# A change to a kernel

A Trainium2 kernel in raw Bass. Each change is traced through the code before it is run; then its result is given, and at the end why.

## The inputs

From the reference program:

~~~python
kernel_name = 'mk_gnn_resnorm_d4_gnn_r64_590b6a'
~~~

The reference program's inputs, by name, type and shape:

~~~text
x: float32 [50000, 256]
src: int32 [25000]
dst: int32 [25000]
edge_type_16: int32 [25000]
edge_type_24: int32 [25000]
edge_weight: float32 [25000]
L0_gnn_W: float32 [256, 512]
L0_gnn_gamma: float32 [256]
L0_gnn_beta: float32 [256]
L1_gnn_W1: float32 [16, 64, 4, 4]
L1_gnn_root1: float32 [256, 256]
L1_gnn_bias1: float32 [256]
L1_gnn_W2: float32 [16, 64, 4, 4]
L1_gnn_root2: float32 [256, 256]
L1_gnn_bias2: float32 [256]
L2_gnn_relation_emb: float32 [24, 256]
L2_gnn_fc_w: float32 [256, 512]
L2_gnn_fc_b: float32 [256]
L3_gnn_W1: float32 [256, 256]
L3_gnn_b1: float32 [256]
L3_gnn_W2: float32 [256, 256]
L3_gnn_b2: float32 [256]
~~~

## The kernel

This version passes the check below. Parts that the changes do not touch are left out, as marked.

~~~python
from contextlib import ExitStack
import numpy as np
import concourse.bass as bass
from concourse import mybir
F32 = mybir.dt.float32
BF16 = mybir.dt.bfloat16
F16 = mybir.dt.float16
I32 = mybir.dt.int32
ALU = mybir.AluOpType
ACT = mybir.ActivationFunctionType
AX = mybir.AxisListType
P = 128
N_NODES, D, N_EDGES = 50000, 256, 25000
TILES = -(-N_NODES // P)
ROWS = TILES * P
RING = 8
HOP, OCT = 16, 8
# ... lines 18 to 21 left out
ITEM_CHUNKS = -(-(MAX_ITEMS + 3 * RING) // P)
ITEMS = ITEM_CHUNKS * P
R1, R2 = 16, 24
ROW = D + 2 * R2
# ... lines 26 to 28 left out
CHUNKS = -(-(N_EDGES // P + R1) // CHUNK_SLOTS) * CHUNK_SLOTS
MESSAGES = CHUNKS * P
EPS = 1e-5
FAR = 1 << 20
# ... lines 33 to 39 stand in the diff
        self.keep = sb(f"{name}_keep", [P, ITEMS], F32)
# ... lines 41 to 47 stand in the diff
                        for k in ("count", "end", "base", "seed", "int", "int2")}
class Relations:
    def __init__(self, sb):
        self.place = sb("rel_place", [EP, EC], I32)
        self.source = sb("rel_source", [EP, EC], I32)
        self.index = sb("rel_index", [P, CHUNKS], I32)
        self.kind = sb("rel_kind", [1, CHUNKS], I32)
class Phase:
    def __init__(self, nc, name):
        self.nc, self.name, self.sems, self.ctx = nc, name, [], ExitStack()
# ... lines 58 to 60 left out
    def sem(self, name):
        s = self.ctx.enter_context(self.nc.semaphore(f"{self.name}_{name}"))
        self.sems.append(s)
        return s
    def pool_dma_sem(self, name):
        return self.nc.alloc_semaphore(f"{self.name}_{name}")
    def sb(self, name, shape, dt):
        return self.ctx.enter_context(self.nc.sbuf_tensor(f"{self.name}_{name}", shape, dt))
    def ps(self, name, shape, dt=F32):
        return self.ctx.enter_context(self.nc.psum_tensor(f"{self.name}_ps_{name}", shape, dt))
# ... lines 71 to 80 left out
def move_tiles(sp, graph, s, tiles, source, result, target, later=(), lead=0):
    streams = [(tiles, source, s["in_x"], s[s["x_done"]], lead)] + list(later)
    leads = sorted({stream[4] for stream in streams})
    regs = {n: [sp.alloc_register(f"{s['name']}_row_{n}_{k}") for k in range(RING)] for n in ["store"] + leads}
    def rows_of(n, field, first_item):
        sp.load(regs[n], graph.table[0:1, field, bass.ds(first_item, RING)])
        return [sp.snap(r, min_val=0, max_val=ALL_ROWS - P) for r in regs[n]]
    def load(stream, row, slot, used=None):
        buffer, origin, loaded, done, _ = stream
        if used is not None:
            sp.wait_ge(done, used)
        sp.dma_start(buffer[:, slot, :], origin[bass.ds(row, P), :]).then_inc(loaded[slot], 16)
# ... lines 93 to 95 left out
    rows = rows_of("store", LOAD, 0)
# ... lines 97 to 100 left out
    for stream in streams:
        for ahead in range(0, stream[4], RING):
            rows = rows_of("store", LOAD, ahead + RING)
            for k in range(min(RING, stream[4] - ahead)):
                load(stream, rows[k], k, ahead + k + 1)
    with sp.Fori(0, groups) as g:
        rows = rows_of("store", STORE, g * RING)
# ... lines 108 to 121 left out
        sp.sem_inc(s["passed"], 1)
        for stream in streams:
            sp.wait_ge(stream[2][slot], (groups + 1 + (stream[4] - slot + RING - 1) // RING) * 16)
            sp.sem_inc(s["passed"], 1)
def gather_rows(pool, graph, s, index, gathered, source, extra=0, field=OTHER, count=N_NODES):
# ... lines 127 to 135 left out
    def gather(pair, slot):
        both = slice(slot, slot + 2)
# ... lines 138 to 140 left out
        pool.sem_inc(s["passed"], 1)
# ... lines 142 to 152 left out
            pool.sem_inc(s["passed"], 1)
# ... lines 154 to 156 left out
        pool.sem_inc(s["passed"], 1)
# ... lines 158 to 160 left out
        pool.sem_inc(s["passed"], 1)
def ring_sems(ph, x_done, g_done="g_done", residual=False):
    s = {k: ph.sem(k) for k in ("zeroed", "out_ready", "passed", "g_zeroed", "index_copied")}
    s["in_x"] = [ph.sem(f"in_x{k}") for k in range(RING)]
# ... lines 165 to 167 left out
        s["in_res"] = [ph.sem(f"in_res{k}") for k in range(RING)]
# ... lines 169 to 173 left out
        self.eng, self.sem, self.count = eng, sem, 0
    def step(self, instruction):
        self.count += 1
        instruction.then_inc(self.sem, 1)
        self.eng.wait_ge(self.sem, self.count)
# ... lines 179 to 192 left out
        self.before = sb("before", [P, P], BF16)
        self.not_before = sb("not_before", [P, P], BF16)
def make_constants(nc, c):
    with Phase(nc, "const") as ph:
        made, numbered, spared = ph.sem("made"), ph.sem("numbered"), ph.sem("spared")
        with nc.Block() as block:
            @block.vector
            def _(dve):
                chain = Chain(dve, spared)
                dve.wait_ge(numbered, 1)
                chain.step(dve.tensor_single_scalar(c.spare_i[:], c.spare_i[:], HOP - 1, op=ALU.bitwise_and))
                chain.step(dve.tensor_scalar(c.spare[:], c.spare_i[:], float(P), float(ROWS), ALU.mult, ALU.add))
            @block.gpsimd
            def _(pool):
                chain = Chain(pool, made)
                loose = dict(allow_small_or_imprecise_dtypes=True, channel_multiplier=0)
                pool.iota(c.iota16[:], [[1, TILES + 1]], 0, **loose)
                pool.iota(c.iota[:], [[1, TILES + 1]], 0, **loose)
                pool.iota(c.item_id[:], [[P, ITEM_CHUNKS]], 0, channel_multiplier=1,
                          allow_small_or_imprecise_dtypes=True)
                chain.step(pool.iota(c.spare_i[:], [[P, ITEM_CHUNKS]], 0, channel_multiplier=1))
                pool.sem_inc(numbered, 1)
                for t in (c.ident, c.ident_b, c.before, c.zeros_b, c.zero_row):
                    chain.step(pool.memset(t[:], 0.0))
                for t in (c.ones, c.ones_b, c.not_before, c.ones_row):
                    chain.step(pool.memset(t[:], 1.0))
                for t in (c.ident, c.ident_b):
                    chain.step(pool.affine_select(out=t[:], in_=t[:], compare_op=ALU.not_equal, fill=1.0, base=0,
                                                  pattern=[[-1, P]], channel_multiplier=1))
                chain.step(pool.affine_select(out=c.before[:], in_=c.before[:], compare_op=ALU.is_ge, fill=1.0,
                                              base=0, pattern=[[-1, P]], channel_multiplier=1))
                chain.step(pool.affine_select(out=c.not_before[:], in_=c.not_before[:], compare_op=ALU.is_ge,
                                              fill=0.0, base=0, pattern=[[-1, P]], channel_multiplier=1))
def sort_edges(nc, c, arrays, graphs, relations, item_records):
    src, dst, kind16, kind24, weight = arrays
    HALF = RING // 2
    with Phase(nc, "sort") as ph:
# ... lines 230 to 257 left out
        s_in, s_dve, s_keys = ph.sem("in"), ph.sem("dve"), ph.sem("keys")
# ... lines 259 to 263 left out
        s_out = [ph.pool_dma_sem(f"out{h}") for h in range(2)]
# ... lines 265 to 267 left out
        with nc.Block() as block:
# ... lines 269 to 279 left out
            def _(dve):
# ... lines 281 to 345 left out
                    chain.step(dve.tensor_tensor(b["base"][:], b["end"][:], b["count"][:], ALU.subtract))
# ... lines 347 to 349 left out
                with dve.Fori(0, EC // RING) as g:
                    for half in range(2):
                        step = g * 2 + half
                        for q in range(HALF):
# ... lines 354 to 356 left out
                            for o in range(2):
                                a = dve.snap(column + o * (EC + 1))
                                dve.wait_ge(s_rank, column * 2 + (o + 1))
                                dve.scalar_tensor_tensor(junk[0:EP, o, :], c.iota[0:EP, :], flat(bucket)[:, bass.ds(a, 1)],
                                                         rank[o][0:EP, :], ALU.is_equal, ALU.mult,
                                                         accum_out=rank_f[:, half, o, q:q + 1]).then_inc(s_read, 1)
# ... lines 363 to 413 left out
            def _(pool):
# ... lines 415 to 422 left out
                def scatter(step, half):
# ... lines 424 to 427 left out
                    for q in range(HALF):
                        for o in range(2):
                            pool.indirect_dma_start(item_records[o][:],
                                                    bass.IndirectOffsetOnAxis(ap=place[:, half, o, q:q + 1], axis=0),
                                                    slot_rec[:, half, o, q, :], None).then_inc(s_out[half], 16)
                def free(half, lap):
                    pool.wait_ge(s_out[half], lap * out_per_half)
# ... lines 435 to 444 left out
def make_items(nc, c, graphs, item_records, item_rows):
    with Phase(nc, "items") as ph:
        ints = ph.sb("ints", [P, 2, 3, ITEM_CHUNKS], I32)
        vals = ph.sb("vals", [P, 2, 4, ITEM_CHUNKS], F32)
        tile_id = ph.sb("tile_id", [P, 2, ITEM_CHUNKS], F32)
        base = ph.sb("base", [P, ITEM_CHUNKS], F32)
        end = ph.sb("end", [P, ITEM_CHUNKS], F32)
        tmp = ph.sb("tmp", [P, ITEM_CHUNKS], F32)
# ... lines 453 to 459 stand in the diff
            def _(dve):
                chain = Chain(dve, s_v)
                for o in range(2):
                    b = graphs[o].buckets
                    n = TILES
                    for q in range(ITEM_CHUNKS):
                        item = c.item_id[:, q:q + 1]
                        chain.step(dve.tensor_scalar(junk[:, 0:n], b["end"][:, 0:n], item, 0.0, ALU.is_le, ALU.add,
                                                     accum_out=tile_id[:, o, q:q + 1]))
                        for what, out in (("base", base), ("end", end)):
                            chain.step(dve.scalar_tensor_tensor(junk[:, 0:n], c.iota[:, 0:n], tile_id[:, o, q:q + 1],
                                                                b[what][:, 0:n], ALU.is_equal, ALU.mult,
                                                                accum_out=out[:, q:q + 1]))
# ... lines 473 to 476 left out
                    chain.step(dve.tensor_scalar(v[:, LAST, :], end[:], -1.0, 0.0, ALU.add, ALU.max))
                    chain.step(dve.tensor_tensor(tmp[:], end[:], c.item_id[:], ALU.subtract))
                    chain.step(dve.tensor_scalar(tmp[:], tmp[:], 1.0, None, ALU.is_equal))
                    chain.step(dve.tensor_tensor(tmp2[:], v[:, LOAD, :], c.spare[:], ALU.subtract))
                    chain.step(dve.tensor_tensor(tmp2[:], tmp2[:], tmp[:], ALU.mult))
                    chain.step(dve.tensor_tensor(v[:, STORE, :], tmp2[:], c.spare[:], ALU.add))
                    chain.step(dve.tensor_copy(ints[:, o, :, :], v[:, 0:3, :]))
                    chain.step(dve.tensor_scalar(gi[:, o:o + 1], b["end"][:, n - 1:n], float(RING - 1), None, ALU.add))
# ... lines 485 to 490 stand in the diff
                    sp.dma_start(graphs[o].meta[:], item_records[o].rearrange("(p i) f -> p i f", p=P)).then_inc(s_in, 16)
                sp.wait_ge(s_tab, 1)
                with nc.allow_non_contiguous_dma(reason="small tables turned once"):
                    for o in range(2):
                        rows_i, rows_f = item_rows[o]
                        for f in range(3):
                            sp.dma_start(rows_i[f].rearrange("(q p) -> p q", p=P), ints[:, o, f, :]).then_inc(s_out, 16)
                        sp.dma_start(rows_f.rearrange("(q p) -> p q", p=P), vals[:, o, KEEP, :]).then_inc(s_out, 16)
                sp.wait_ge(s_out, 128)
# ... lines 500 to 508 stand in the diff
def one_hot(dve, c, graph, out, item, weight, sem):
    dve.tensor_scalar(out, c.iota[:, 0:P], graph.meta[:, bass.ds(item, 1), NODE],
                      weight, ALU.is_equal, ALU.mult).then_inc(sem, 1)
class Pair:
    def __init__(self, group, n):
        self.number = group * PAIRS + n
        self.item = group * RING + 2 * n
        self.slot = 2 * n % RING
        self.lap = group + n // PAIRS
        self.both = slice(self.slot, self.slot + 2)
    def each(self):
        return [(self.item + q, self.slot + q) for q in range(2)]
    def wait(self, eng, sem):
        eng.wait_ge(sem, self.number + 1)
    def wait_items(self, eng, sem):
        eng.wait_ge(sem, self.item + 2)
def keep_busy(pe, c, spare, n):
    for _ in range(n):
# ... lines 527 to 530 left out
        for step, ahead in steps:
# ... lines 532 to 537 left out
class Norm:
    def __init__(self, ph, name, eps, slots=RING):
        self.sum, self.minus_mean, self.squares, self.sd, self.scale, self.bias = (
            ph.sb(f"{name}_{k}", [P, slots], F32) for k in ("sum", "minus_mean", "squares", "sd", "scale", "bias"))
# ... lines 542 to 545 left out
        self.eps = eps
# ... lines 547 to 549 left out
    def square(self, act, pair, values):
        pair.wait(act, self.centred)
        for q, (j, k) in enumerate(pair.each()):
            if self.junk_slots == 4 and q >= 4:
                act.wait_ge(self.squared, j - 3)
            act.activation(self.junk[:, k % self.junk_slots, :], values[:, k, :], ACT.Square, bias=self.minus_mean[:, k:k + 1],
                           accum_out=self.squares[:, k:k + 1]).then_inc(self.squared, 1)
    def spread(self, act, pair, values):
# ... lines 558 to 570 left out
        for _, k in pair.each():
# ... lines 572 to 575 left out
def mean_layer(nc, c, graph, w, gamma, beta, eps, x_in, x_out):
    with Phase(nc, "l0") as ph:
        x, gathered, agg_t, x_t, products, scaled, shifted, summed, result = (
# ... lines 579 to 582 left out
        ps_a = [ph.ps(f"a{k}", [P, 2 * D])[:, 0:D] for k in range(2)]
        ps_x = [ph.ps(f"x{k}", [P, 2 * D])[:, 0:D] for k in range(2)]
        ps_b = [ph.ps(f"b{k}", [P, 2 * D])[:, 0:D] for k in range(4)]
        s = ring_sems(ph, "summed", "a_done")
# ... lines 587 to 677 left out
def count_edges(nc, c, graphs, all_node_rows, relations, rel_source):
    HALF = RING // 2
    graph, node_rows = graphs[1], all_node_rows[1]
    with Phase(nc, "count") as ph:
# ... lines 682 to 687 left out
        hot_t = ph.sb("hot_t", [P, 2, RING, P], F32)
# ... lines 689 to 700 left out
        LISTS = 20
# ... lines 702 to 737 left out
                    sp.sem_inc(s["passed"], 1)
# ... lines 739 to 762 left out
                dve.sem_inc(s["passed"], 1)
# ... lines 764 to 769 left out
                    dve.sem_inc(s["passed"], 1)
                    dve.tensor_scalar(hot_t[:, h], row[:, h], c.item_id[:, 0:1], None, ALU.is_equal).then_inc(s["hot_t"], 1)
# ... lines 772 to 788 left out
                dve.tensor_scalar(graph.share[:], graph.share[:], 1.0, None, ALU.max).then_inc(s["chain"], 1)
# ... lines 790 to 834 left out
def message_phase(nc, c, relations, name, blocks, x_in, messages):
    with Phase(nc, name) as ph:
        R = CHUNK_RING
# ... lines 838 to 840 left out
        ps_x = [ph.ps(f"x{k}", [P, 2, D]) for k in range(2)]
        ps_m = [ph.ps(f"m{k}", [P, 2, D]) for k in range(2)]
        ps_spare = ph.ps("spare", [P, 2 * D])[:, 0:TILES + 1]
        s_wide, s_zeroed, s_turned, s_xt, s_product, s_message, s_out = (
            ph.sem(k) for k in ("wide", "zeroed", "turned", "xt", "product", "message", "out"))
        s_stored = [ph.sem(f"stored{k}") for k in range(R // 2)]
        s_passed = ph.sem("passed")
# ... lines 848 to 935 left out
def relation_layer(nc, c, graph, name, root, bias, eps, x_in, messages, x_out, residual=None, project=None):
# ... lines 937 to 940 left out
        res, summed = (None, None) if residual is None else (ph.sb(k, [P, RING, D], F32) for k in ("res", "summed"))
# ... lines 942 to 949 left out
        ps_x = [ph.ps(f"x{k}", [P, 2, D]) for k in range(2)]
# ... lines 951 to 956 left out
        norm = Norm(ph, "norm", eps) if residual is not None else None
# ... lines 958 to 1081 left out
        x, gathered, agg_t, x_t, mix_t, biased, leaky, summed, result = (
            ph.sb(k, [P, RING, D], F32) for k in ("x", "gathered", "agg_t", "x_t", "mix_t", "biased", "leaky", "summed",
                                                  "result"))
# ... lines 1085 to 1087 left out
        square_sum, length, guarded, inverse = (ph.sb(k, [P, RING], F32) for k in ("square_sum", "length", "guarded",
                                                                                   "inverse"))
        ps_a = [ph.ps(f"a{k}", [P, 2 * D])[:, 0:D] for k in range(2)]
        ps_x = [ph.ps(f"x{k}", [P, 2 * D])[:, 0:D] for k in range(2)]
        ps_b = [ph.ps(f"b{k}", [P, 2 * D])[:, 0:D] for k in range(4)]
        s = ring_sems(ph, "summed", "a_done")
# ... lines 1094 to 1096 left out
        norm = Norm(ph, "norm", eps)
# ... lines 1098 to 1204 left out
        self.v, self.log, self.y, self.a, self.b, self.root = (
            ph.sb(f"{name}_{k}", [P, HOP], F32) for k in ("v", "log", "y", "a", "b", "root"))
        self.have_v, self.logged, self.first, self.s_a, self.s_b, self.done = (
            ph.sem(f"{name}_{k}") for k in ("have_v", "logged", "first", "s_a", "s_b", "done"))
# ... lines 1209 to 1225 left out
class Octet:
    def __init__(self, group, n):
        self.number = group * 2 + n
        self.item = group * HOP + OCT * n
        self.base = OCT * (n % 2)
        self.half = n % 2
        self.lap = group + n // 2
        self.both = slice(self.base, self.base + OCT)
        self.dynamic = not isinstance(self.number, int)
    def each(self):
        return [(self.item + q, self.base + q) for q in range(OCT)]
    def after(self, n):
        return self.dynamic or self.number >= n
# ... lines 1239 to 1244 left out
def run_octets(eng, graph, steps):
    hops = load_hops(eng, graph)
    for n in range(-max(ahead for _, ahead in steps), 0):
        for step, ahead in steps:
# ... lines 1249 to 1254 left out
def part(step, n):
    return lambda o: step(o, n)
def attention_hop(nc, c, graph, name, node_rows, w, x_in, x_out, residual=None):
    last_hop = residual is not None
    width = D if last_hop else ROW
    with Phase(nc, name) as ph:
        x = ph.sb("x", [P, HOP, D], F32)
        head = ph.sb("head", [P, HOP, R2], F32)
# ... lines 1263 to 1265 left out
        hot_t = ph.sb("hot_t", [P, HOP, P], F32)
# ... lines 1267 to 1269 left out
        agg = ph.sb("agg", [P, OCT, D], F32)
        y = ph.sb("y", [P, HOP, D], F32)
        result = ph.sb("result", [P, HOP, width], F32)
        both, own = ph.sb("both", [P, OCT, R2], F32), ph.sb("own", [P, OCT, R2], F32)
        plain, score, old_top = ph.sb("plain", [P, OCT], F32), ph.sb("score", [P, HOP], F32), ph.sb("old_top", [P, OCT], F32)
        peak, top = ph.sb("peak", [P, OCT], F32), ph.sb("top", [P, HOP + 1], F32)
        minus, shrink, below = (ph.sb(k, [P, 2, OCT], F32) for k in ("minus", "shrink", "below"))
        share, denom, guarded, inverse, total_sq = (ph.sb(k, [P, HOP], F32) for k in ("share", "denom", "guarded", "inverse", "total_sq"))
# ... lines 1278 to 1288 stand in the diff
        s = {k: ph.sem(k) for k in (
            "zeroed", "g_zeroed", "passed", "index_copied", "out_ready", "hot", "kind", "masked", "looked", "both", "own", "plain",
            "score", "e_done", "peak", "top", "wrapped", "old_top", "minus", "below", "shrunk", "chance", "p_turned", "made",
# ... lines 1292 to 1298 stand in the diff
            norm, inv2 = Norm(ph, "norm", None, HOP), InverseRoot(ph, "inv2")
# ... lines 1300 to 1306 stand in the diff
                def load_names(octet):
                    if octet.after(2):
                        sp.wait_ge(s["masked"], octet.number - 1)
# ... lines 1310 to 1338 stand in the diff
                        k = octet.base + q
                        sp.wait_ge(s["out_ready"], octet.item + (q + 2))
                        sp.dma_start(x_out[bass.ds(rows[q], P), :], result[:, k, :]).then_inc(s["stored"][k], 16)
                hops = load_hops(sp, graph)
# ... lines 1343 to 1356 left out
                with sp.Fori(0, hops) as g:
                    for n in range(2):
                        if last_hop:
                            load_res(Octet(g, n + 1))
                        load_x(Octet(g, n + 3))
                        load_names(Octet(g, n + 5))
                        load_heads(Octet(g, n + 5))
                        store(Octet(g, n))
# ... lines 1365 to 1380 stand in the diff
                limit = pool.alloc_register(f"limit_{name}")
                pool.reg_mov(limit, N_NODES - 1)
                pool.memset(gathered[:], 0.0).then_inc(s["g_zeroed"], 1)
                pool.wait_ge(s["g_zeroed"], 1)
                def gather(octet):
                    for h in range(2):
                        quad = slice(h * 4, h * 4 + 4)
                        if octet.after(2):
                            pool.wait_ge(s["agg_done"], octet.item + (h * 4 + 4 - 2 * OCT))
                            pool.sem_inc(s["passed"], 1)
                        pool.tensor_copy(index[:, octet.half, quad], graph.meta[:, bass.ds(octet.item + h * 4, 4), OTHER].bitcast(I32))\
                            .then_inc(s["index_copied"], 1)
                        pool.wait_ge(s["index_copied"], octet.number * 2 + (h + 1))
                        pool.sem_inc(s["passed"], 1)
# ... lines 1395 to 1399 left out
                hops = load_hops(pool, graph)
                for n in range(3):
                    gather(Octet(0, n))
                with pool.Fori(0, hops) as g:
                    for n in range(2):
                        gather(Octet(g, n + 3))
                for k in range(4):
                    pool.wait_ge(in_g[k], (hops + (2 - k // 2)) * 64)
# ... lines 1408 to 1413 stand in the diff
                        pass_wait(dve, s, s["looked"], o.number - 1)
                        pass_wait(dve, s, s["e_done"], o.number - 1)
                    dve.tensor_scalar(hot_t[:, o.both, :], row[:, o.both, :], c.item_id[:, 0:1], None, ALU.is_equal)\
                        .then_inc(s["hot"], 1)
                    dve.tensor_scalar(mask[:, o.both, :], row[:, o.both, :], c.item_id[:, 0:1], MASK, ALU.not_equal, ALU.mult)\
                        .then_inc(s["masked"], 1)
                    dve.tensor_tensor(kind[:, o.both, :],
                                      graph.meta[:, bass.ds(o.item, OCT), KIND].unsqueeze(2).broadcast_to([P, OCT, R2]),
                                      c.iota[:, 0:R2].unsqueeze(1).broadcast_to([P, OCT, R2]), ALU.is_equal)\
                        .then_inc(s["kind"], 1)
                def scores(o):
                    for h in range(2):
                        pass_wait(dve, s, in_g[o.half * 2 + h], (o.lap + 1) * 64)
                    o.wait(dve, s["looked"])
                    dve.tensor_tensor(both[:], ps_a, gathered[:, o.both, D:D + R2], ALU.add).then_inc(s["both"], 1)
                    pass_wait(dve, s, s["kind"], o.number + 1)
                    o.wait(dve, s["both"])
                    dve.tensor_tensor(own[:], both[:], kind[:, o.both, :], ALU.mult).then_inc(s["own"], 1)
# ... lines 1432 to 1436 left out
                def add_up(o, h):
                    if h == 0:
                        pass_wait(dve, s, s["shrunk"], o.number + 1)
                    pass_wait(dve, s, s["agg_done"], o.item + h * 4 + 4)
                    for j, k in o.each()[h * 4:h * 4 + 4]:
                        dve.wait_ge(s["agg"], j + 1)
                        dve.scalar_tensor_tensor(agg[:, k % OCT, :], agg[:, (k - 1) % OCT, :],
                                                 shrink[:, o.half, k % OCT:k % OCT + 1], ps_g[:, k % OCT, :],
                                                 ALU.mult, ALU.add).then_inc(s["agg"], 1)
                def divide(o):
                    pass_wait(dve, s, s["shrunk"], o.number + 1)
                    pass_wait(dve, s, s["chance"], o.item + OCT)
                    before = (o.base - 1) % HOP
                    if o.after(1):
                        dve.wait_ge(s["den"], o.number)
# ... lines 1452 to 1454 left out
                    dve.tensor_scalar(guarded[:, o.both], denom[:, o.both], 1e-30, None, ALU.max).then_inc(s["guarded"], 1)
                    o.wait(dve, s["guarded"])
                    dve.reciprocal(inverse[:, o.both], guarded[:, o.both]).then_inc(s["inverted"], 1)
                def add_self(o, h):
                    if h == 0:
# ... lines 1460 to 1469 stand in the diff
                    dve.tensor_reduce(peak[:], ps_e[:], AX.X, ALU.max).then_inc(s["peak"], 1)
                    if o.after(1):
                        pass_wait(dve, s, s["wrapped"] if o.half == 0 else s["top"], o.lap if o.half == 0 else o.number)
                    o.wait(dve, s["peak"])
                    dve.tensor_tensor_scan(top[:, o.base + 1:o.base + 1 + OCT], restart[:, bass.ds(o.item, OCT)], peak[:],
                                           top[:, o.base:o.base + 1], ALU.add, ALU.max).then_inc(s["top"], 1)
# ... lines 1476 to 1485 left out
                def have_square(o):
                    o.wait_items(dve, s["squared"])
                    dve.tensor_scalar(inv.v[:, o.both], total_sq[:, o.both], TINY, None, ALU.max).then_inc(inv.have_v, 1)
                def finish(o):
                    dve.wait_ge(s["projected"], o.number * 4 + 4)
                    dve.tensor_tensor(result[:, o.both, D:], ps_p, w.heads_bias[:].unsqueeze(1).broadcast_to([P, OCT, 2 * R2]),
# ... lines 1492 to 1501 stand in the diff
                def have_variance(o):
                    o.wait_items(dve, norm.squared)
                    dve.tensor_scalar(inv2.v[:, o.both], norm.squares[:, o.both], 1.0 / D, EPS, ALU.mult, ALU.add)\
                        .then_inc(inv2.have_v, 1)
                def shift_bias(o):
                    o.wait(dve, inv2.done)
                    dve.tensor_tensor(norm.bias[:, o.both], norm.minus_mean[:, o.both], inv2.root[:, o.both],
                                      ALU.mult).then_inc(norm.shifted, 1)
# ... lines 1510 to 1514 left out
                dve.sem_inc(s["agg"], 1)
                dve.sem_inc(s["out_ready"], 1)
                if last_hop:
                    steps = [(add_residual, 0), (scores, 2), (divide, 1), (part(add_up, 0), 1), (centre, 0), (part(add_up, 1), 1),
# ... lines 1519 to 1522 left out
                else:
                    steps = [(divide, 1), (scores, 2), (part(add_up, 0), 1), (part(add_self, 0), 1), (part(add_up, 1), 1),
# ... lines 1525 to 1529 left out
            def _(act):
# ... lines 1531 to 1541 left out
                def chances(o, h):
# ... lines 1543 to 1546 left out
                    for j, k in o.each()[h * 4:h * 4 + 4]:
                        act.activation(chance[:, k % OCT, :], ps_e[:, k % OCT, :], ACT.Exp,
                                       bias=below[:, o.half, k % OCT:k % OCT + 1], accum_out=share[:, k:k + 1])\
# ... lines 1550 to 1566 left out
                if last_hop:
                    steps = [(lambda o: norm.square(act, o, y), 0), (lambda o: measure(o, 0, OCT), 1), (decay, 2),
# ... lines 1569 to 1571 left out
                else:
                    steps = [(part(evacuate, 0), 0), (lambda o: measure(o, 0, 4), 1), (part(evacuate, 1), 0), (part(evacuate, 2), 0),
# ... lines 1574 to 1578 left out
            def _(pe):
                def aggregate(o, n):
                    if n % 2 == 0:
                        pe.wait_ge(s["made"], o.number * 2 + (n // 2 + 1))
                        pe.wait_ge(in_g[o.half * 2 + n // 2], (o.lap + 1) * 64)
                        pe.sem_inc(s["passed"], 1)
                    for j, k in o.each()[2 * n:2 * n + 2]:
                        if o.after(1):
                            pe.wait_ge(s["agg"], o.item + (2 * n + 3 - OCT))
                        pe.matmul(ps_g[:, k % OCT, :], hot[:, k % OCT, :], gathered[:, k, 0:D], start=True, stop=True)\
                            .then_inc(s["agg_done"], 1)
                def spread(o):
                    o.wait(pe, s["score"])
                    o.wait(pe, s["masked"])
                    for h in range(2):
                        first = o.base + h * 4
                        if o.after(1):
                            pe.wait_ge(s["made"], o.number * 2 + (h - 1))
                        pe.matmul(ps_e[:, h * 4:h * 4 + 4, :], c.ident_b[:], mask[:, first:first + 4, :], start=True, stop=False)
                        for q in range(4):
                            last = pe.matmul(ps_e[:, h * 4 + q, :], score[:, first + q:first + q + 1].broadcast_to([P, P]),
                                             c.ident[:], start=False, stop=(q == 3))
                    last.then_inc(s["e_done"], 1)
                def turn_chances(o, h):
                    pe.wait_ge(s["chance"], o.item + h * 4 + 4)
                    for q in range(4):
                        last = pe.transpose(ps_e[:, h * 4 + q, :], chance[:, h * 4 + q, :], c.ident[:])
# ... lines 1606 to 1618 stand in the diff
                    pe.wait_ge(s["yt"], o.number * 4 + (n + 1))
                    for j, k in o.each()[2 * n:2 * n + 2]:
                        for f in range(2):
                            last = pe.transpose(ps_x[:, k % 2, f * P:(f + 1) * P], result[:, k, f * P:(f + 1) * P], c.ident[:])
                    last.then_inc(s["turned"], 1)
                def project(o, n):
                    if n == 0:
                        pe.wait_ge(s["both"], o.number + 3)
                    pe.wait_ge(s["yt"], o.number * 4 + (n + 2))
                    for j, k in o.each()[2 * n:2 * n + 2]:
                        for f in range(2):
# ... lines 1630 to 1658 stand in the diff
        rel = ph.sb("rel", [P, 2, R2], F32)
        bias2 = ph.sb("bias2", [P, D], F32)
        ps_h = ph.ps("h", [P, 2 * D])
        ps_t = ph.ps("t", [P, 2 * D])
        s_in, s_v, s_fc = ph.sem("in"), ph.sem("v"), ph.sem("fc")
        with nc.Block() as block:
            @block.sync
            def _(sp):
                n = 0
                halves = "(b p) o -> p b o"
                for dst, src in ((w.l0[:], a["L0_gnn_W"].rearrange(halves, p=P)),
# ... lines 1670 to 1681 left out
                    sp.dma_start(dst, src).then_inc(s_in, 16)
# ... lines 1683 to 1689 left out
            def _(dve):
# ... lines 1691 to 1693 left out
                dve.wait_ge(s_in, 14 * 16)
# ... lines 1695 to 1700 left out
            def _(pe):
                pe.wait_ge(s_in, 14 * 16)
                for f in range(2):
                    for side in range(2):
                        out = ps_h[:, (f * 2 + side) * R2:(f * 2 + side + 1) * R2]
                        first = (1 - side) * D + f * P
                        for b in range(2):
                            pe.matmul(out, fc[:, b, first:first + P], rel[:, b, :], start=(b == 0), stop=(b == 1))
                for b in range(2):
                    last = pe.matmul(ps_t[:, 0:R2], fc[:, b, 2 * D:].broadcast_to([P, P]), rel[:, b, :], start=(b == 0), stop=(b == 1))
                last.then_inc(s_fc, 1)
def build(nc, a, out):
    def dram(name, shape, dt=F32):
        return nc.dram_tensor(name, shape, dt).ap()
    with ExitStack() as ctx:
        def sb(name, shape, dt):
# ... lines 1717 to 1723 stand in the diff
        item_rows = [(dram(f"rows_i{o}", (3, ITEMS), I32), dram(f"rows_f{o}", (ITEMS,))) for o in range(2)]
# ... lines 1725 to 1748 stand in the diff
def laid_out(inputs):
    a = {k: np.asarray(v) for k, v in inputs.items()}
    x = np.zeros((ALL_ROWS, D), np.float32)
    x[:N_NODES] = a["x"]
# ... lines 1753 to 1772 left out
~~~

## The check

Each version is built for the chip and then run in the instruction-level simulator with its race detector on. The run must end, and the outputs must be finite and agree with the reference within bounds. A version can fail by a data race, a semaphore race, a deadlock, NaN or inf, wrong values, a read of memory that it has not written, or a refusal by the build. The simulator fills memory that was never written with NaN and refuses most reads of bytes that still belong to an earlier tile.

## Change 1, to the kernel above

~~~diff
--- before.py
+++ after.py
@@ -33,7 +33,7 @@
 assert EP * EC == N_EDGES and max(R1, R2) < GROUP
 OTHER, NODE, KIND, WEIGHT, MESSAGE = range(5)
 FIELDS = 5
-LOAD, STORE, LAST = range(3)
+LOAD, STORE, LAST, SLOT = range(4)
 class Graph:
     def __init__(self, sb, name, shares):
         self.meta = sb(f"{name}_meta", [P, ITEMS, FIELDS], F32)
@@ -41,7 +41,7 @@
         if shares:
             self.first = sb(f"{name}_first", [P, ITEMS], F32)
             self.share = sb(f"{name}_share", [P, ITEMS], F32)
-        self.table = sb(f"{name}_table", [1, 3, ITEMS], I32)
+        self.table = sb(f"{name}_table", [1, 4, ITEMS], I32)
         self.groups = sb(f"{name}_groups", [1, 1], I32)
     def prepare(self, sb, name):
         self.buckets = {k: sb(f"{name}_{k}", [P, TILES + 1], I32 if k.startswith("int") else F32)
@@ -453,7 +453,8 @@
         tmp2 = ph.sb("tmp2", [P, ITEM_CHUNKS], F32)
         junk = ph.sb("junk", [P, TILES + 1], F32)
         gi = ph.sb("gi", [P, 2], I32)
-        s_v, s_tab, s_out, s_in = ph.sem("v"), ph.sem("tab"), ph.sem("out"), ph.sem("in")
+        rows_on = ph.sb("rows_on", [1, ITEMS // OCT, OCT], I32)
+        s_v, s_tab, s_out, s_in, s_table = ph.sem("v"), ph.sem("tab"), ph.sem("out"), ph.sem("in"), ph.sem("table")
         KEEP = 3
         with nc.Block() as block:
             @block.vector
@@ -485,6 +486,13 @@
                     chain.step(dve.tensor_single_scalar(graphs[o].groups[0:1, 0:1], gi[0:1, o:o + 1], RING.bit_length() - 1,
                                                         op=ALU.logical_shift_right))
                 dve.drain().then_inc(s_tab, 1)
+                dve.wait_ge(s_table, 32)
+                for g in graphs:
+                    rows = g.table[:, LOAD, :].rearrange("a (o k) -> a o k", k=OCT)
+                    chain.step(dve.tensor_tensor(rows_on[:], rows, rows[:, :, 0:1].broadcast_to([1, ITEMS // OCT, OCT]),
+                                                 ALU.subtract))
+                    chain.step(dve.tensor_single_scalar(g.table[:, SLOT, :].rearrange("a (o k) -> a o k", k=OCT), rows_on[:], 7,
+                                                        op=ALU.logical_shift_right))
             @block.sync
             def _(sp):
                 for o in range(2):
@@ -500,9 +508,9 @@
                 for o in range(2):
                     g = graphs[o]
                     rows_i, rows_f = item_rows[o]
-                    sp.dma_start(g.table[:], rows_i.rearrange("(a f) i -> a f i", a=1)).then_inc(s_in, 16)
+                    sp.dma_start(g.table[:, 0:3, :], rows_i.rearrange("(a f) i -> a f i", a=1)).then_inc(s_table, 16)
                     sp.dma_start(g.keep[:], rows_f.partition_broadcast(P)).then_inc(s_in, 16)
-                sp.wait_ge(s_in, 96)
+                sp.wait_ge(s_in, 64)
 def pass_wait(eng, s, sem, value):
     eng.wait_ge(sem, value)
     eng.sem_inc(s["passed"], 1)
@@ -1278,11 +1286,14 @@
         squares = ph.sb("squares", [P, OCT, D], F32)
         restart = ph.sb("restart", [P, ITEMS], F32)
         res = ph.sb("res", [P, OCT, D], F32) if last_hop else None
+        def slots_of(eng, regs, octet, h):
+            eng.load(regs, graph.table[0:1, SLOT, bass.ds(octet.item + 4 * h, 4)])
+            return [eng.snap(r, min_val=0, max_val=OCT - 1) for r in regs]
         y_t = None if last_hop else ph.sb("y_t", [P, 4, D], F32)
         ps_g = ph.ps("g", [P, OCT, D])
         ps_e = ph.ps("e", [P, OCT, P])
         ps_x = ph.ps("x", [P, 2, D])
-        ps_spare = ps_x[:].rearrange("p k d -> p (k d)")[:, 0:TILES + 1]
+        ps_spare = (ps_x if last_hop else ps_g[:, 0:2, :])[:].rearrange("p k d -> p (k d)")[:, 0:TILES + 1]
         ps_s = ph.ps("s", [P, 2 * D])
         ps_a = ps_s[:, 0:OCT * R2].rearrange("p (k r) -> p k r", r=R2)
         ps_p = ps_s[:, 0:OCT * 2 * R2].rearrange("p (k r) -> p k r", r=2 * R2)
@@ -1292,7 +1303,7 @@
             "agg_done", "agg", "den", "guarded", "inverted", "y", "squared", "scaled", "turned", "yt", "projected", "summed")}
         s["stored"] = [ph.sem(f"stored{k}") for k in range(HOP)]
         in_row, in_head, in_res = ([ph.sem(f"{n}{k}") for k in range(2)] for n in ("in_row", "in_head", "in_res"))
-        in_x = [ph.sem(f"in_x{k}") for k in range(4)]
+        in_x = [ph.sem(f"in_x{k}") for k in range(2)]
         in_g = [ph.pool_dma_sem(f"in_g{k}") for k in range(4)]
         inv = InverseRoot(ph, "inv")
         if last_hop:
@@ -1300,7 +1311,8 @@
         with nc.Block() as block:
             @block.sync
             def _(sp):
-                regs = {n: [sp.alloc_register(f"{name}_row_{n}_{k}") for k in range(OCT)] for n in ("store", "x", "head", "res")}
+                regs = {n: [sp.alloc_register(f"{name}_row_{n}_{k}") for k in range(OCT)] for n in ("store",)}
+                first_row = {n: sp.alloc_register(f"{name}_first_{n}") for n in ("x", "head", "res")}
                 def rows_of(n, field, octet):
                     sp.load(regs[n], graph.table[0:1, field, bass.ds(octet.item, OCT)])
                     return [sp.snap(r, min_val=0, max_val=ALL_ROWS - P) for r in regs[n]]
@@ -1310,29 +1322,28 @@
                         sp.sem_inc(s["passed"], 1)
                     sp.dma_start(row[:, octet.both, :], node_rows[bass.ds(octet.item, OCT), :].partition_broadcast(P))\
                         .then_inc(in_row[octet.half], 16)
+                def tiles_of(n, octet, source):
+                    sp.load(first_row[n], graph.table[0:1, LOAD, bass.ds(octet.item, 1)])
+                    first = sp.snap(first_row[n], min_val=0, max_val=ROWS - P)
+                    return source[bass.ds(first, OCT * P), :].rearrange("(k p) d -> p k d", p=P)
                 def load_x(octet):
-                    rows = rows_of("x", LOAD, octet)
-                    for q in range(OCT):
-                        if octet.after(2) and q % 4 == 0:
-                            sp.wait_ge(s["y"], octet.item + (q + 4 - 2 * OCT))
-                            sp.sem_inc(s["passed"], 1)
-                        sp.dma_start(x[:, octet.base + q, :], x_in[bass.ds(rows[q], P), 0:D])\
-                            .then_inc(in_x[octet.half * 2 + q // 4], 16)
+                    tiles = tiles_of("x", octet, x_in)
+                    if octet.after(2):
+                        sp.wait_ge(s["y"], octet.item - OCT)
+                        sp.sem_inc(s["passed"], 1)
+                    sp.dma_start(x[:, octet.both, :], tiles[:, :, 0:D]).then_inc(in_x[octet.half], 16)
                 def load_heads(octet):
-                    rows = rows_of("head", LOAD, octet)
+                    tiles = tiles_of("head", octet, x_in)
                     if octet.after(2):
                         sp.wait_ge(s["looked"], octet.number - 1)
                         sp.sem_inc(s["passed"], 1)
-                    for q in range(OCT):
-                        sp.dma_start(head[:, octet.base + q, :], x_in[bass.ds(rows[q], P), D + R2:])\
-                            .then_inc(in_head[octet.half], 16)
+                    sp.dma_start(head[:, octet.both, :], tiles[:, :, D + R2:]).then_inc(in_head[octet.half], 16)
                 def load_res(octet):
-                    rows = rows_of("res", LOAD, octet)
+                    tiles = tiles_of("res", octet, residual)
                     if octet.after(1):
                         sp.wait_ge(s["summed"], octet.item)
                         sp.sem_inc(s["passed"], 1)
-                    for q in range(OCT):
-                        sp.dma_start(res[:, q, :], residual[bass.ds(rows[q], P), 0:D]).then_inc(in_res[octet.half], 16)
+                    sp.dma_start(res[:], tiles[:, :, 0:D]).then_inc(in_res[octet.half], 16)
                 def store(octet):
                     rows = rows_of("store", STORE, octet)
                     for q in range(OCT):
@@ -1365,16 +1376,15 @@
                 for k in range(HOP):
                     sp.wait_ge(s["stored"][k], (hops + 1) * 16)
                     sp.sem_inc(s["passed"], 1)
-                for h in range(4):
-                    sp.wait_ge(in_x[h], (hops + (2 - h // 2)) * 64)
+                for h in range(2):
+                    sp.wait_ge(in_x[h], (hops + (2 - h)) * 16)
                     sp.sem_inc(s["passed"], 1)
-                for h in range(2):
-                    sp.wait_ge(in_head[h], (hops + (3 - h)) * (OCT * 16))
+                    sp.wait_ge(in_head[h], (hops + (3 - h)) * 16)
                     sp.sem_inc(s["passed"], 1)
                     sp.wait_ge(in_row[h], (hops + (3 - h)) * 16)
                     sp.sem_inc(s["passed"], 1)
                     if last_hop:
-                        sp.wait_ge(in_res[h], (hops + (1 - h)) * (OCT * 16))
+                        sp.wait_ge(in_res[h], (hops + (1 - h)) * 16)
                         sp.sem_inc(s["passed"], 1)
             @block.gpsimd
             def _(pool):
@@ -1408,6 +1418,7 @@
                     pool.sem_inc(s["passed"], 1)
             @block.vector
             def _(dve):
+                dve_regs = [dve.alloc_register(f"{name}_dve_slot_{k}") for k in range(4)]
                 def find_nodes(o):
                     pass_wait(dve, s, in_row[o.half], (o.lap + 1) * 16)
                     if o.after(2):
@@ -1460,10 +1471,11 @@
                         o.wait(dve, s["inverted"])
                         if o.after(1):
                             pass_wait(dve, s, s["out_ready"] if last_hop else s["scaled"], o.item - (OCT - 1))
-                    pass_wait(dve, s, in_x[o.half * 2 + h], (o.lap + 1) * 64)
+                        pass_wait(dve, s, in_x[o.half], (o.lap + 1) * 16)
+                    at = slots_of(dve, dve_regs, o, h)
                     for j, k in o.each()[h * 4:h * 4 + 4]:
                         dve.wait_ge(s["agg"], j + 2)
-                        dve.scalar_tensor_tensor(y[:, k, :], agg[:, k % OCT, :], inverse[:, k:k + 1], x[:, k, :],
+                        dve.scalar_tensor_tensor(y[:, k, :], agg[:, k % OCT, :], inverse[:, k:k + 1], x[:, bass.ds(at[k % 4] + o.base, 1), :],
                                                  ALU.mult, ALU.add).then_inc(s["y"], 1)
                 def maximum(o):
                     o.wait(dve, s["e_done"])
@@ -1492,10 +1504,12 @@
                                       ALU.add).then_inc(s["out_ready"], OCT)
                 def add_residual(o):
                     pass_wait(dve, s, inv.done, o.number + 1)
-                    pass_wait(dve, s, in_res[o.half], (o.lap + 1) * (OCT * 16))
-                    for j, k in o.each():
-                        dve.scalar_tensor_tensor(y[:, k, :], y[:, k, :], inv.root[:, k:k + 1], res[:, k % OCT, :],
-                                                 ALU.mult, ALU.add, accum_out=norm.sum[:, k:k + 1]).then_inc(s["summed"], 1)
+                    pass_wait(dve, s, in_res[o.half], (o.lap + 1) * 16)
+                    for h in range(2):
+                        at = slots_of(dve, dve_regs, o, h)
+                        for j, k in o.each()[h * 4:h * 4 + 4]:
+                            dve.scalar_tensor_tensor(y[:, k, :], y[:, k, :], inv.root[:, k:k + 1], res[:, bass.ds(at[k % 4], 1), :],
+                                                     ALU.mult, ALU.add, accum_out=norm.sum[:, k:k + 1]).then_inc(s["summed"], 1)
                 def centre(o):
                     o.wait_items(dve, s["summed"])
                     norm.centre(dve, o)
@@ -1606,13 +1620,17 @@
                     last.then_inc(s["p_turned"], 1)
                 def look_up(o):
                     o.wait(pe, s["hot"])
-                    pe.wait_ge(in_head[o.half], (o.lap + 1) * (OCT * 16))
+                    pe.wait_ge(in_head[o.half], (o.lap + 1) * 16)
                     if o.after(1):
                         pe.wait_ge(s["both"], o.number)
                     if o.after(3) and not last_hop:
                         pe.wait_ge(s["out_ready"], o.item - 15)
-                    for j, k in o.each():
-                        last = pe.matmul(ps_a[:, k % OCT, :], hot_t[:, k, :], head[:, k, :], start=True, stop=True)
+                    for h in range(2):
+                        at = slots_of(pe, pe_regs, o, h)
+                        for j, k in o.each()[4 * h:4 * h + 4]:
+                            last = pe.matmul(ps_a[:, k % OCT, :], hot_t[:, k, :],
+                                             head[:, bass.ds(at[k % 4] + o.base, 1), :].rearrange("p k r -> p (k r)"),
+                                             start=True, stop=True)
                     last.then_inc(s["looked"], 1)
                 def turn(o, n):
                     pe.wait_ge(s["scaled"], o.item + (2 * n + 3))
@@ -1630,29 +1648,35 @@
                             last = pe.matmul(ps_p[:, k % OCT, :], y_t[:, k % 4, f * P:(f + 1) * P], w.heads[:, f, :],
                                              start=(f == 0), stop=(f == 1))
                     last.then_inc(s["projected"], 1)
+                pe_regs = [pe.alloc_register(f"{name}_pe_slot_{k}") for k in range(4)]
                 def fill(o, n):
+                    if not last_hop:
+                        pe.wait_ge(s["agg"], o.item + 3)
                     keep_busy(pe, c, ps_spare, n)
                 if last_hop:
-                    steps = [(part(aggregate, n), 1) for n in range(4)] + [(spread, 2), (part(fill, 30), 2), (look_up, 3),
-                                                                           (part(turn_chances, 0), 2), (part(turn_chances, 1), 2)]
+                    steps = [(part(aggregate, n), 1) for n in range(4)] + [
+                        (spread, 2), (part(fill, 24), 2), (look_up, 3), (part(fill, 4), 2), (part(turn_chances, 0), 2),
+                        (part(turn_chances, 1), 2), (part(fill, 4), 2)]
                 else:
                     steps = [(part(aggregate, 0), 1), (part(aggregate, 1), 1), (part(turn, 0), 0), (part(aggregate, 2), 1),
                              (part(aggregate, 3), 1), (spread, 2), (part(turn, 1), 0), (part(project, 0), 0), (part(turn, 2), 0),
-                             (part(project, 1), 0), (part(project, 2), 0), (part(turn, 3), 0), (part(turn_chances, 0), 2),
-                             (part(project, 3), 0), (part(turn_chances, 1), 2), (look_up, 3)]
+                             (part(project, 1), 0), (part(fill, 4), 1), (part(project, 2), 0), (part(turn, 3), 0),
+                             (part(turn_chances, 0), 2), (part(project, 3), 0), (part(fill, 4), 1), (part(turn_chances, 1), 2),
+                             (look_up, 3), (part(fill, 4), 1)]
                 run_octets(pe, graph, steps)
 class Weights:
     def __init__(self, sb):
-        self.l0 = sb("l0_w", [P, 4, D], F32)
-        self.gamma, self.beta = sb("gamma", [P, D], F32), sb("beta", [P, D], F32)
-        self.root = [sb(f"root{k}", [P, 2, D], F32) for k in range(2)]
-        self.bias = [sb(f"l1_bias{k}", [P, D], F32) for k in range(2)]
         self.heads = sb("heads_w", [P, 2, 2 * R2], F32)
         self.heads_bias = sb("heads_bias", [P, 2 * R2], F32)
         self.l3 = [sb(f"l3_w{k}", [P, 2, D], F32) for k in range(2)]
         self.l3_bias = sb("l3_bias", [P, D], F32)
         self.eps = sb("eps", [P, 1], F32)
         self.shift = sb("shift", [P, 1], F32)
+    def hold_first(self, sb):
+        self.l0 = sb("l0_w", [P, 4, D], F32)
+        self.gamma, self.beta = sb("gamma", [P, D], F32), sb("beta", [P, D], F32)
+        self.root = [sb(f"root{k}", [P, 2, D], F32) for k in range(2)]
+        self.bias = [sb(f"l1_bias{k}", [P, D], F32) for k in range(2)]
 def load_weights(nc, c, w, a):
     with Phase(nc, "weights") as ph:
         fc = ph.sb("fc", [P, 2, 2 * D + 1], F32)
@@ -1717,7 +1741,7 @@
             return ctx.enter_context(nc.sbuf_tensor(name, shape, dt))
         c, w = Constants(sb), Weights(sb)
         graphs = [Graph(sb, "by_src", False), Graph(sb, "by_dst", True)]
-        relations = Relations(sb)
+        by_src, by_dst = graphs
         item_records = [dram(f"item_records{o}", (P * ITEMS, FIELDS)) for o in range(2)]
         rel_source = dram("rel_source_rows", (MESSAGES, 1), I32)
         messages = dram("messages", (MESSAGES, D))
@@ -1725,24 +1749,28 @@
         node_rows = [dram(f"node_rows{o}", (ITEMS, P), F16) for o in range(2)]
         x1, h, x3 = (dram(n, (ALL_ROWS, D)) for n in ("x1", "h", "x3"))
         x2, z = (dram(n, (ALL_ROWS, ROW)) for n in ("x2", "z"))
-        make_constants(nc, c)
-        with ExitStack() as prep:
-            def sb_prep(name, shape, dt):
-                return prep.enter_context(nc.sbuf_tensor(name, shape, dt))
-            for g, n in zip(graphs, ("src", "dst")):
-                g.prepare(sb_prep, n)
-            sort_edges(nc, c, [a[n] for n in ("src", "dst", "edge_type_16", "edge_type_24", "edge_weight")],
-                       graphs, relations, item_records)
-            make_items(nc, c, graphs, item_records, item_rows)
-        load_weights(nc, c, w, a)
-        by_src, by_dst = graphs
-        count_edges(nc, c, graphs, node_rows, relations, rel_source)
-        mean_layer(nc, c, by_src, w.l0, w.gamma, w.beta, w.eps, a["x"], x1)
-        message_phase(nc, c, relations, "ma", a["L1_gnn_W1"], x1, messages)
-        relation_layer(nc, c, by_dst, "l1a", w.root[0], w.bias[0], w.eps, x1, messages, h)
-        message_phase(nc, c, relations, "mb", a["L1_gnn_W2"], h, messages)
-        relation_layer(nc, c, by_dst, "l1b", w.root[1], w.bias[1], w.eps, h, messages, x2, residual=x1,
-                       project=(w.heads, w.heads_bias))
+        with ExitStack() as first:
+            def sb_first(name, shape, dt):
+                return first.enter_context(nc.sbuf_tensor(name, shape, dt))
+            w.hold_first(sb_first)
+            relations = Relations(sb_first)
+            make_constants(nc, c)
+            with ExitStack() as prep:
+                def sb_prep(name, shape, dt):
+                    return prep.enter_context(nc.sbuf_tensor(name, shape, dt))
+                for g, n in zip(graphs, ("src", "dst")):
+                    g.prepare(sb_prep, n)
+                sort_edges(nc, c, [a[n] for n in ("src", "dst", "edge_type_16", "edge_type_24", "edge_weight")],
+                           graphs, relations, item_records)
+                make_items(nc, c, graphs, item_records, item_rows)
+            load_weights(nc, c, w, a)
+            count_edges(nc, c, graphs, node_rows, relations, rel_source)
+            mean_layer(nc, c, by_src, w.l0, w.gamma, w.beta, w.eps, a["x"], x1)
+            message_phase(nc, c, relations, "ma", a["L1_gnn_W1"], x1, messages)
+            relation_layer(nc, c, by_dst, "l1a", w.root[0], w.bias[0], w.eps, x1, messages, h)
+            message_phase(nc, c, relations, "mb", a["L1_gnn_W2"], h, messages)
+            relation_layer(nc, c, by_dst, "l1b", w.root[1], w.bias[1], w.eps, h, messages, x2, residual=x1,
+                           project=(w.heads, w.heads_bias))
         attention_hop(nc, c, by_src, "l2a", node_rows[0], w, x2, z)
         attention_hop(nc, c, by_src, "l2b", node_rows[0], w, z, x3, residual=x2)
         interaction_layer(nc, c, by_dst, w.l3[0], w.l3[1], w.l3_bias, w.eps, x3, out)
~~~

### Trace

1. The hunks in order.
- Table: field `SLOT`, `table` grows to `[1, 4, ITEMS]`.
- `make_items`: `rows_on`, semaphore `s_table`; DVE computes `SLOT` after `s_table >= 32`; table DMA narrowed to `0:3`; `s_in` wait 96 to 64.
- `attention_hop`: `slots_of` loads four registers from `SLOT`; `ps_spare` moves to `ps_g[:, 0:2, :]` in the non-last hop; `in_x` 4 to 2 semaphores.
- SP: one DMA per octet for `x`, `head`, `res` from `OCT * P` consecutive rows; final waits rescaled.
- DVE: `add_self`, `add_residual` read `x`, `res` at a register offset.
- PE: `look_up` reads `head` at a register offset; `fill` gains a wait on `agg` and new places in both step lists.
- `Weights.hold_first`, `build`: some weights and `relations` are freed before the attention hops.

2. `make_items` counts. `s_in` gets two `meta` DMAs and two `keep` DMAs: 64, as waited. The old 96 was six DMAs, two of which now go to `s_table`: 32, the DVE's wait. Both totals are full counts. `s_tab` is raised by `dve.drain()` before the new wait, so SP can reach the table DMAs: no cycle. DVE reads field 0 and writes field 3 through `chain.step`, and `rows_on` is rewritten only after the chained shift. The last step is waited by the DVE itself before the phase ends. Closed.

3. Operand legality. `dve.tensor_tensor(rows_on[:], rows, ..., ALU.subtract)` is int32 on partition 0; rows stay near 50048 plus spare, under 2^24, so the fp32 ALU is exact. A shift by 7 divides by `P` = 128. `ITEMS` is a multiple of 128, hence of `OCT`. `ps_g[:, 0:2, :][:]` is 512 contiguous fp32 columns, of which `TILES + 1` = 392 are used: one bank.

4. Range of `SLOT`. Is the value always in 0..7? `tile_id` counts buckets with `end <= item`, so it does not fall as the item rises. If each tile owns at least one item, eight consecutive items span at most eight tiles and the difference is 0..7. The `STORE` logic writes a tile only at its last item (`end - item == 1`), which needs one item per tile for every output row to be written. For padding items `tile_id` is 391; if `LOAD` there were reset below the octet's first row, the difference would be negative and the logical shift huge. The lines 473 to 476 that form `LOAD` are left out.

5. DRAM bounds. `first` is snapped to `ROWS - P` = 49920; the read ends at 49920 + 1024 = 50944. Spare rows are `ROWS + (i & 15) * P`, up to 50048 + 2048 = 52096, and the store's snap uses `ALL_ROWS - P`, so the tensors cover that. Are rows 50048..50943 written? They are spare slots 0..6, written by stores of non-last items (`STORE = spare` when `tmp` is 0). Padding items past the end are non-last, and so are first items of tiles with several items; `ring` layers store there with `HOP - 1` masking, so slots 0..6 are filled if some non-last item has each residue. With roughly 391 plus extra items this is likely, but the item counts depend on data. Unused tiles are only copied by DMA, and compute reads them only at `SLOT`. The source tensors were finished in earlier phases (`x2`, `z`), and each hop stores to a different tensor, so no DRAM overlap arises.

6. `in_x`. Octet number n uses half n % 2 with `lap` = n // 2. Loop loads are numbers 2g+3 and 2g+4; the prologue (left out) must hold 0, 1, 2. Half 0 then has 2 + hops loads, half 1 has 1 + hops: `(hops + (2 - h)) * 16` agrees. Reuse: number 2 (item 16) waits `y >= 8`, all eight `add_self` of number 0, which came after `in_x[0] >= 16`. So one DMA per semaphore is in flight. The wait moved under `h == 0`; `part(add_self, 0)` must precede h = 1 on the DVE, and the in-order sequencer then covers both. Closed as far as the printed list goes.

7. `in_head`, `in_res`. Heads: prologue 0..4 gives 3 and 2, plus hops: `hops + 3 - h`. Reuse waits `looked >= number - 1`, the `look_up` of number − 2, one increment on the last matmul; the Trainium skill, "TensorE: Matmul & The Clock Gate", states that matmuls complete in program order. Res: number 0 in the prologue, loop 2g+1, 2g+2: `hops + 1 - h`. Number 1 waits `summed >= 8`. All agree.

8. Registers. `dve_regs` are reloaded between groups of four, each followed by `snap`; the engine's own stream orders load and use. `x` index is `at + o.base`, at most 7 + 8 = 15 < `HOP`. `head` is the moving operand, its offset along the free dimension. SP drops from 32 registers to 11.

9. The new `fill` in the non-last hop writes `ps_g` slots 0 and 1, bank 0 of `ps_g` (2 × 256 × 4 = 2048 bytes). `agg` starts at 1 (`dve.sem_inc(s["agg"], 1)`), and item j's add raises it to j + 2. `fill` has ahead 1, the same octet as `aggregate`. For octet 0 it waits `agg >= 3`: items 0 and 1 have been read out of slots 0, 1. For octet 5 (item 40): `agg >= 43`, items 40 and 41. Slots 2..7, still being read, lie in banks 1..3. The next DVE read of bank 0 is item 8, behind `agg_done >= 12`, from matmuls issued after the fills; those have `start=True` and overwrite the junk. The Trainium skill, "PSUM — Partial Sum Buffer", says `first_mm` clears bits only in its own bank; no group is open in bank 0 across a fill. Race closed.

10. Can that wait deadlock? In trip t the first fill needs DVE `add_up(t+1, 0)` to have done two items. On the DVE it follows `divide(t+1)` and `scores(t+2)`. `scores(t+2)` needs `look_up(t+2)`, done in trip t−1, and `find_nodes`. `divide(t+1)` and `add_up` need `shrunk` and `chance` of t+1, which stem from `spread(t+1)` in trip t−1, and `agg_done`, raised at the start of trip t. DVE work of trip t−1, `finish(t−1)` included, needs `projected` of PE trip t−1. Also `project(0)`'s wait `both >= number + 3` already holds the PE until `scores(t+2)`. ACT's list begins with `evacuate 0` of t, needing `turn(t, 0)`, issued before the fill; `decay` ran at ahead 2. In the prologue trip −1, fill(0) needs `add_up(0, 0)`, whose inputs come from trips −2 and −1's aggregates. The rest of the DVE and ACT lists is left out; the printed part has no cycle.

11. Last hop: `ps_spare` stays `ps_x`, unused by `turn` there; the extra fills have no reader and no wait. Freed tensors: the hops and `interaction_layer` use `heads`, `heads_bias`, `l3`, `l3_bias`, `eps`, `shift`, all kept; no printed line of theirs names `gamma` or `beta`, though parts of the hop's norm are left out. Table growth is `ITEMS * 4` bytes per graph against more than 14 KiB freed.

12. Weighing. No printed line gives a certain fault. Possible ones: copied spare rows never written (step 5), then a `SLOT` out of range for padding items (step 4). The riskiest new access is the junk matmul into `ps_g` bank 0, closed by `pe.wait_ge(s["agg"], o.item + 3)`. The forecast is a pass.

Verdict before the run: it passes the check (chance of passing: 66 in 100).

### Result

The version produced NaN or inf.

~~~text
NonfiniteError: z has 3072 nan elements, 12.5%
~~~

## Trying a fix

Step 5: the message's 24576 elements are one head load of `z`, 128 × 8 × 24, and 3072 are one tile: an unwritten spare row past `ROWS`. A repair must keep every window below `ROWS`; clamping its start does so for `x`, `head` and `res`.

~~~diff
--- before.py
+++ after.py
@@ -43,4 +43,5 @@
             self.share = sb(f"{name}_share", [P, ITEMS], F32)
         self.table = sb(f"{name}_table", [1, 4, ITEMS], I32)
+        self.start = sb(f"{name}_start", [1, ITEMS // OCT, 1], I32)
         self.groups = sb(f"{name}_groups", [1, 1], I32)
     def prepare(self, sb, name):
@@ -490,5 +491,6 @@
                 for g in graphs:
                     rows = g.table[:, LOAD, :].rearrange("a (o k) -> a o k", k=OCT)
-                    chain.step(dve.tensor_tensor(rows_on[:], rows, rows[:, :, 0:1].broadcast_to([1, ITEMS // OCT, OCT]),
+                    chain.step(dve.tensor_scalar(g.start[:], rows[:, :, 0:1], float(ROWS - OCT * P), None, ALU.min))
+                    chain.step(dve.tensor_tensor(rows_on[:], rows, g.start[:].broadcast_to([1, ITEMS // OCT, OCT]),
                                                  ALU.subtract))
                     chain.step(dve.tensor_single_scalar(g.table[:, SLOT, :].rearrange("a (o k) -> a o k", k=OCT), rows_on[:], 7,
@@ -1324,6 +1326,6 @@
                         .then_inc(in_row[octet.half], 16)
                 def tiles_of(n, octet, source):
-                    sp.load(first_row[n], graph.table[0:1, LOAD, bass.ds(octet.item, 1)])
-                    first = sp.snap(first_row[n], min_val=0, max_val=ROWS - P)
+                    sp.load(first_row[n], graph.start[0:1, bass.ds(octet.number, 1), 0])
+                    first = sp.snap(first_row[n], min_val=0, max_val=ROWS - OCT * P)
                     return source[bass.ds(first, OCT * P), :].rearrange("(k p) d -> p k d", p=P)
                 def load_x(octet):
~~~

The window now starts at row 49024 at most and ends at 50048, so it holds only real tiles. `SLOT` is taken from the same clamped start: tile 390 gets 390 - 383 = 7, still in range. `start` adds `ITEMS // OCT` words per graph, a small space risk. Padding items likely hold at most tile 390, since the earlier kernel read those rows cleanly. The last hop has not run yet and may hide a second fault. Chance of passing: 80 in 100.

The patched version passed the check.

The run confirms that the clamped window ends the read of unwritten `z` rows that the head load made; it was not run on a chip. In "l2b" `x` comes from the same rows of `z`, while `res` comes from `x2`, of which no message names an unwritten row. "The last hop has not run yet" was wrong: only "l2b" reads `z`, so the failing run had already reached the last hop. Keeping every window below `ROWS` is one repair; writing the spare rows before they are read would be another. Each octet still takes one DMA per tensor, and the only wait added is that of one `chain.step` per graph in `make_items`. The last window starts earlier and so reloads some tiles. What padding items hold in `LOAD` was a guess at left-out lines; the pass does not show it.

## Why change 1 failed

Under this check, a merged read of a tensor that the kernel itself fills may cover only rows that some store has written. Here `first` was allowed up to `ROWS - P`, while the window takes `OCT * P` rows from it. By the code, a non-last item stores to spare tile `item & (HOP - 1)`; padding that starts near item 391, residue 7, likely leaves spare tile 0 of `z` unwritten. Before the change each DMA loaded only the tile at its own item's `LOAD` row.

On a chip (not run) the read is in bounds and compute reads only the `SLOT` tiles, so likely only the checker objects.

The trace in hindsight. Step 5 asked the right question and answered it on a guess: "With roughly 391 plus extra items this is likely". `N_EDGES / TILES` is about 64 edges per tile against `P` = 128 per item, so extra items are likely rare. Working through the octet at item 384 by hand (with one item per tile, rows 49152..50175) would have shown that it covers tiles 384..391, and that tile 391 is spare tile 0. The step also leaned on "`ring` layers store there", but the rows of `z` are written by "l2a". "Unused tiles are only copied by DMA" assumed that a copy is unchecked; the message shows that it is checked.

Step 12 ranked this first, yet it called the junk matmul the riskiest new access and forecast a pass. Step 11's "more than 14 KiB freed" holds: `hold_first` has 12288 bytes a partition, and the four tensors of `Relations` add more than 3000, since `EP * EC` is 25000 with `EP` at most 128 and `CHUNKS` is at least 211. The second suspicion, `SLOT` for padding items, was reported in neither run; the patch leaves `LOAD` unchanged but takes `SLOT` from the clamped start.

To carry over. When per-item DMAs are merged into one DMA over a fixed window of consecutive rows, compute the last window's end against the rows surely written, and name for each source tensor the store that writes any row beyond them.
